# A change to a kernel

A Trainium2 kernel in raw Bass. Each change is traced through the code before it is run; then its result is given, and at the end why.

## The inputs

From the reference program:

~~~python
kernel_name = 'mk_metaformer_d1_conv_nhwc256_r4_3808c6'
~~~

The reference program's inputs, by name, type and shape:

~~~text
x: float32 [4, 32, 32, 64]
L0_conv_ln_g: float32 [64]
L0_conv_ln_b: float32 [64]
L0_conv_in_proj_w: float32 [256, 64]
L0_conv_conv_w: float32 [128, 4]
L0_conv_conv_b: float32 [128]
L0_conv_x_proj_w: float32 [36, 128]
L0_conv_dt_proj_w: float32 [128, 4]
L0_conv_dt_proj_b: float32 [128]
L0_conv_A_log: float32 [128, 16]
L0_conv_D: float32 [128]
L0_conv_out_proj_w: float32 [64, 128]
L0_conv_proj_w: float32 [64, 64]
L0_conv_proj_b: float32 [64]
L0_conv_skip_scale: float32 [1]
L0_ffn_gate_w: float32 [64, 8]
L0_ffn_gate_b: float32 [8]
L0_ffn_w1: float32 [8, 64, 256]
L0_ffn_b1: float32 [8, 256]
L0_ffn_w2: float32 [8, 256, 64]
L0_ffn_b2: float32 [8, 64]
~~~

## The kernel

This version passes the check below. Parts that the changes do not touch are left out, as marked.

~~~python
from contextlib import ExitStack
import concourse.bass as bass
from concourse import mybir
ALU = mybir.AluOpType
ACT = mybir.ActivationFunctionType
AX = mybir.AxisListType.X
F32 = mybir.dt.float32
BF16 = mybir.dt.bfloat16
I32 = mybir.dt.int32
P = 128
B, H, W, C = 4, 32, 32, 64
L = H * W
T = L // P
# ... lines 14 to 17 left out
HALF = 512
E, F = 8, 256
CAP = (B * L * 5 // 4 + E - 1) // E
ET = CAP // P
LN_C_EPS, LN_EPS = 1e-6, 1e-5
R_RES, R_PRB, R_ID, ROW = C, 2 * C, 2 * C + 1, 2 * C + 2
UNITS = [(b, 0, T) for b in range(B - 1)] + [(B - 1, 0, T // 2), (B - 1, T // 2, T // 2)]
# ... lines 25 to 31 stand in the diff
    def __init__(self, eng, sem, turn, steps):
        self.eng, self.sem, self.base, self.steps, self.n = eng, sem, turn * steps, steps, 0
    def __call__(self, ins):
        self.n += 1
        assert self.n <= self.steps
        ins.then_inc(self.sem, 1)
        self.eng.wait_ge(self.sem, self.base + self.n)
    def end(self):
        assert self.n == self.steps, (self.n, self.steps)
def metaformer_layer(nc, x, ln_g, ln_b, in_proj_w, conv_w, conv_b, x_proj_w, dt_proj_w, dt_proj_b, A_log,
                     D, out_proj_w, proj_w, proj_b, skip_scale, gate_w, gate_b, w1, b1, w2, b2, out):
    x_dram = x.rearrange("b h w c -> (b h w) c").rearrange("(b t p) c -> b p t c", b=B, p=P)
    out_rows = out.rearrange("b h w c -> (b h w) c")
    out_dram = out_rows.rearrange("(b t p) c -> b p t c", b=B, p=P)
    slots_dram = nc.dram_tensor("slots", (E * CAP, ROW), F32, kind="Internal").ap()
    bc_rows = nc.dram_tensor("bc_rows", (B, 2 * N, L), F32, kind="Internal").ap()
    with ExitStack() as ctx:
        def sb(name, shape, dt=F32):
            return ctx.enter_context(nc.sbuf_tensor(name, shape, dt))
        def sem(name):
            return ctx.enter_context(nc.semaphore(name))
        Bp = ctx.enter_context(nc.psum_tensor("Bp", [P, L], F32))
        Cp = ctx.enter_context(nc.psum_tensor("Cp", [P, L], F32))
        Yp = ctx.enter_context(nc.psum_tensor("Yp", [P, L], F32))
        M0 = ctx.enter_context(nc.psum_tensor("M0", [P, HALF], F32))
        M1 = ctx.enter_context(nc.psum_tensor("M1", [P, HALF], F32))
        ident = sb("ident", [P, P])
        tri = sb("tri", [P, P], BF16)
        ones = sb("ones", [P, P], BF16)
# ... lines 61 to 73 stand in the diff
        cb = sb("cb", [P, 1])
        xbc = sb("xbc", [2 * N, P])
        xdt = sb("xdt", [R, P])
        dtw = sb("dtw", [P, R])
# ... lines 78 to 85 left out
        gfold = sb("gfold", [C, C + 1])
        skcol = sb("skcol", [P, 1])
        cen = sb("cen", [C, C])
        sk = sb("sk", [C, C])
# ... lines 90 to 96 stand in the diff
        b1c = sb("b1c", [P, 2 * E])
        b2s = sb("b2s", [P, E, C])
        tapA = sb("tapA", [P, P])
        tapB = sb("tapB", [P, P])
# ... lines 101 to 106 left out
        PW = sb("PW", [C + 1, C])
        xs_in = sb("xs_in", [P, B, T, C])
# ... lines 109 to 111 left out
        du = sb("du", [P, 2, L])
        bcs = sb("bcs", [P, 2, L])
        fs = sb("fs", [P, 6, B * T])
        fz = sb("fz", [P, B, T, C])
        xnT = sb("xnT", [P, 3, L + 3])
        small = sb("small", [P, L], mybir.dt.uint8)
        tabs = sb("tabs", [P, L])
        trel = sb("trel", [P, L])
        te = sb("te", [P, L])
        dA = sb("dA", [P, 3, L])
        h = sb("h", [P, 3, L])
        prod = sb("prod", [P, 4, L])
        csb = sb("csb", [P, CSLOTS, L])
# ... lines 125 to 148 stand in the diff
            for d in dims:
                size *= d
            flat = buf[:, :, :].rearrange("p a l -> p (a l)")[:, start:start + size]
            names = "abcd"[:len(dims)]
# ... lines 153 to 158 left out
        squares = within(prod, 0, B * T, C)
        rows4 = within(h, 0, 4, ET, ROW)
        rows3 = within(csb, 0, 3, ET, ROW)
# ... lines 162 to 168 left out
        fin = within(dA, 2 * L, ET, C).bitcast(I32)
        x_first, x_rest = sem("x_first"), sem("x_rest")
        w_first, w_in, late_in = sem("w_first"), sem("w_in"), sem("late_in")
        pool_const, pool_init = sem("pool_const"), sem("pool_init")
        taps_done = sem("taps_done")
        bc_stored = sem("bc_stored")
        b_in = [sem(f"b_in{i}") for i in range(CSLOTS)]
        c_in = [sem(f"c_in{i}") for i in range(CSLOTS)]
        conv_tr, conv_ev, w_fold, w_tr, w_ev, w_mm, w_ready, aneg_done, a_exp = map(
            sem, "conv_tr conv_ev w_fold w_tr w_ev w_mm w_ready aneg_done a_exp".split())
        n_sum, n_mean, n_xm, n_sq, n_var, n_rstd, n_z = map(sem, "n_sum n_mean n_xm n_sq n_var n_rstd n_z".split())
        (f_tr, f_top, f_mx, f_xcr, f_mz, f_zr, f_silu, f_gate, f_bc, f_row, f_dt, f_am, f_abs, f_exp, f_one, f_ln, f_sq, f_less, f_high, f_pick, f_delta, f_du) = map(sem, (
             "f_tr f_top f_mx f_xcr f_mz f_zr f_silu f_gate f_bc f_row "
# ... lines 182 to 190 stand in the diff
        e_zero, e_tr, e_xT, e_up, e_h0, e_h1, e_dn, e_y, e_yo, e_dve, e_diff = map(sem, (
            "e_zero e_tr e_xT e_up e_h0 e_h1 e_dn e_y e_yo e_dve e_diff").split())
        def at(buf, b):
            return buf[:, b % 2, :]
        def at_half(buf, b, q):
            return buf[:, b % 2, q * HALF:(q + 1) * HALF]
        def at_tiles(buf, b):
            return buf[:, bass.ds(b, 1), :, :].rearrange("p b t c -> p (b t) c")
        def over(col, n):
            return col.unsqueeze(2).broadcast_to([P, col.shape[1], n])
        def first(b):
            return isinstance(b, int) and b == 0
        def last(v):
            return v == V - 1
        def span(v):
            return slice(UNITS[v][1] * P, (UNITS[v][1] + UNITS[v][2]) * P)
        def halves(v):
            return [q for q in range(2) if UNITS[v][1] <= 4 * q < UNITS[v][1] + UNITS[v][2]]
        def quads(v):
# ... lines 210 to 215 stand in the diff
        def bank(f, stage, q):
            if stage == "norm":
                return (M0, M1)[q][:, :]
            if stage == "rows":
                return (M1 if first(f) and q == 0 else M0)[:, :]
            if not first(f):
                return (M1 if (stage, q) == ("conv", 0) else M0)[:, :]
# ... lines 223 to 225 left out
        def _(sp):
            sp.dma_start(xs_in[:, 0], x_dram[0]).then_inc(x_first, 16)
            for dst, src in ((wi[:, :, :], in_proj_w.rearrange("(h p) c -> p h c", p=P)), (cw[:, :], conv_w),
                             (gcol[:, :], ln_g.unsqueeze(1)), (bcol[:, :], ln_b.unsqueeze(1)),
                             (cb[:, :], conv_b.unsqueeze(1))):
                sp.dma_start(dst, src).then_inc(w_first, 16)
# ... lines 232 to 239 left out
            sp.dma_start(xs_in[:, 1:B], x_dram[1:B].rearrange("b p t c -> p b t c")).then_inc(x_rest, 16)
            for dst, src in ((w1s[0:C, :, :], w1.rearrange("e c f -> c e f")),
                             (w2s[:, :, :, :], w2.rearrange("e (h f) c -> f e h c", h=2)),
                             (b2s[:, :, :], b2.unsqueeze(0).broadcast_to([P, E, C]))):
                sp.dma_start(dst, src).then_inc(late_in, 16)
            def store_rows(s):
                sp.wait_ge(f_row, 2 * s + 2)
                sp.dma_start(bc_rows[s], bcs[0:2 * N, s % 2, :]).then_inc(bc_stored, 16)
            def bring_B(v, n):
                k, b, c = N * v + n, UNITS[v][0], span(v)
                if k >= CSLOTS:
                    sp.wait_ge(s_mul, k - CSLOTS + 1)
                sp.dma_start(bsb[:, k % CSLOTS, c], bc_rows[b, n:n + 1, c].broadcast_to([P, c.stop - c.start])
                             ).then_inc(b_in[k % CSLOTS], 16)
            def bring_C(v, n):
                k, b, c = N * v + n, UNITS[v][0], span(v)
                if k >= CSLOTS:
# ... lines 257 to 262 stand in the diff
                bring_B(v, 0)
                bring_B(v, 1)
                for n in range(N):
                    bring_C(v, n)
                    if n + 2 < N:
# ... lines 268 to 273 stand in the diff
                             ).then_inc(e_in[e], 16)
        @block.gpsimd
        def _(pool):
            po = nc.gpsimd
            po.memset(ident[:, :], 0.0).then_inc(pool_init, 1)
            po.memset(tri[:, :], 1.0).then_inc(pool_init, 1)
# ... lines 280 to 294 stand in the diff
            pool.wait_ge(pool_init, 3)
            pool.wait_ge(fill_done, 1)
            po.affine_select(out=ident[:, :], in_=ident[:, :], compare_op=ALU.not_equal, fill=1.0, base=0,
                             pattern=[[-1, P]], channel_multiplier=1)
            po.iota(fill[:, R_ID:R_ID + 1].bitcast(I32), pattern=[[0, 1]], base=NOWHERE,
# ... lines 300 to 306 stand in the diff
            pool.wait_ge(fill_done, 2)
            po.dma_start(slots_dram.rearrange("(k p) r -> p k r", p=P),
                         fill[:, :].unsqueeze(1).broadcast_to([P, E * ET, ROW])).then_inc(b_sent, 16)
            def input_norm(k, b0, b1):
# ... lines 311 to 313 left out
                po.tensor_tensor(fs[:, 1, c], fs[:, 0, c], invC[:, 0:m], ALU.mult).then_inc(n_mean, 1)
                pool.wait_ge(n_mean, k + 1)
                po.tensor_tensor(z, xin, over(fs[:, 1, c], C), ALU.subtract).then_inc(n_xm, 1)
                pool.wait_ge(n_var, k + 1)
                link = Chain(pool, n_rstd, k, 3)
                link(po.tensor_tensor(fs[:, 3, c], fs[:, 2, c], in_scale[:, 0:m], ALU.mult))
                link(po.tensor_tensor(fs[:, 4, c], fs[:, 3, c], in_eps[:, 0:m], ALU.add))
                link(po.tensor_tensor(fs[:, 5, c], fs[:, 4, c], mhalf[:, 0:m], ALU.pow))
                link.end()
                po.tensor_tensor(z, z, over(fs[:, 5, c], C), ALU.mult).then_inc(n_z, 1)
            def scan(v, n):
# ... lines 325 to 329 left out
                po.tensor_tensor(prod[:, k % 4, c], h[:, k % 3, c], csb[:, k % CSLOTS, c], ALU.mult).then_inc(s_pP, 1)
            def front(f, n):
                if n == 13:
                    pool.wait_ge(f_ln, f + 1)
                    po.tensor_tensor(tabs[:, :], yt_free[:, :], tabs[:, :], ALU.subtract).then_inc(f_less, 1)
# ... lines 335 to 378 stand in the diff
                for k in range(ET):
                    po.indirect_dma_start(out_rows, bass.IndirectOffsetOnAxis(
                        ap=xe[e][:, k, R_ID:R_ID + 1].bitcast(I32), axis=0), yo[:, e % 2, k, :], None,
                        bounds_check=B * L - 1, oob_is_err=False).then_inc(e_out[e % 2], 16)
# ... lines 383 to 385 left out
        def _(act):
            ac = nc.scalar
            def act_set():
                ac.preload_act_table_set("natural_log_exp_and_others")
            def front(f, n):
                if n == 0:
                    if first(f):
                        act.wait_ge(w_first, 16 * 5)
                    for q in range(2):
                        act.wait_ge(f_tr, 2 * f + q + 1)
                        ac.activation(xnT[0:C, f % 3, 3 + q * HALF:3 + (q + 1) * HALF], bank(f, "norm", q)[0:C], ACT.Identity,
                                      bias=bcol[:, :], scale=gcol[:, :])
                        ac.activation(xnT[C:P, f % 3, 2 + q * HALF:2 + (q + 1) * HALF], bank(f, "norm", q)[0:C],
                                      ACT.Identity, bias=bcol[:, :], scale=gcol[:, :]).then_inc(f_top, 1)
                if first(f):
                    if n in (3, 4):
                        q = n - 3
                        act.wait_ge(f_mx, q + 1)
                        ins = ac.activation(u[:, 0, HB[q]], bank(f, "conv", q), ACT.Silu, bias=cb[:, :])
                        if q == 1:
                            ins.then_inc(f_silu, 1)
                    if n in (5, 6):
                        q = n - 5
                        act.wait_ge(f_mz, q + 1)
                        ins = ac.activation(sz[:, 0, HB[q]], bank(f, "gate", q), ACT.Silu)
# ... lines 411 to 414 left out
                else:
# ... lines 416 to 427 left out
                    if n == 7:
                        act.drain()
                        ac.activation(at(u, f), at(u, f), ACT.Silu).then_inc(f_silu, 1)
                        ac.activation(at(sz, f), at(sz, f), ACT.Silu).then_inc(f_gate, 1)
                        act_set()
                for q in range(2):
                    if n == (BC_ALONE if first(f) else 8 + q):
# ... lines 435 to 437 left out
                        ac.activation(bcs[:, f % 2, HB[q]], bank(f, "rows", q), ACT.Copy).then_inc(f_row, 1)
                if first(f) and n in (10, 11):
                    act.wait_ge(f_dt, n - 9)
                    ac.activation(tabs[:, HB[n - 10]], bank(f, "step", n - 10), ACT.Abs,
                                  bias=dtb[:, :]).then_inc(f_abs, 1)
                if first(f) and n == 11:
                    act.drain()
                    ac.activation(at(du, f), tabs[:, :], ACT.Exp, scale=-1.0).then_inc(f_exp, 1)
# ... lines 446 to 452 stand in the diff
                    ac.activation(tabs[:, HB[q]], bank(f, "step", q), ACT.Abs, bias=dtb[:, :])
                    ac.activation(trel[:, HB[q]], bank(f, "step", q), ACT.Relu, bias=dtb[:, :]).then_inc(f_am, 1)
                if not first(f) and n == 11:
                    act.drain()
                    if f >= 2:
                        act.wait_ge(s_mul, 16 * (f - 1))
                    ac.activation(at(du, f), tabs[:, :], ACT.Exp, scale=-1.0)
                    act.drain()
                    ac.activation(yt_free[:, :], at(du, f), ACT.Copy, bias=1.0)
                if not first(f) and n == 12:
# ... lines 463 to 469 stand in the diff
                    act.wait_ge(s_scan, k - 2)
                ac.activation(dA[:, k % 3, c], delta[:, c], ACT.Exp, scale=aneg[:, n:n + 1]).then_inc(s_dA, 1)
            def carry(n):
                k = N * CARRY + n
                act.wait_ge(s_scan, k + 1)
                ac.activation(hl[:, n:n + 1], h[:, k % 3, HALF - 1:HALF], ACT.Copy).then_inc(s_hl, 1)
            def inverse_root(o, nt):
                ac.activation(bs[:, o + 1, 0:nt], bs[:, o, 0:nt], ACT.Ln, scale=1.0 / C, bias=eps5[:, 0:1])
                act.drain()
                return ac.activation(bs[:, o + 2, 0:nt], bs[:, o + 1, 0:nt], ACT.Exp, scale=-0.5)
            def back(v, n):
                nt = UNITS[v][2]
                if n == 2:
                    act.wait_ge(b_op, v + 1)
                    ac.activation(sq[:, 0:nt, :], tiles(M0[:, 0:nt * C], C, nt), ACT.Square).then_inc(b_sq, 1)
                    if not last(v):
                        ac.activation(y2[:, 0:nt, :], tiles(M0[:, 0:nt * C], C, nt), ACT.Copy).then_inc(b_y2, 1)
# ... lines 487 to 492 stand in the diff
                    ac.activation(bT[:, HB[q]], M1[0:C + 1, :], ACT.Copy).then_inc(b_n2T, 1)
                if n in (8, 9) and n - 8 < nt // 4:
                    q = n - 8
                    act.wait_ge(b_tr3, quads(v) + q + 1)
                    ac.activation(bT[0:C, HB[q]], M1[0:C, :], ACT.Copy).then_inc(b_h3T, 1)
# ... lines 498 to 512 stand in the diff
                ac.activation(squares[:, b0 * T:b1 * T, :], fz[:, b0:b1].rearrange("p b t c -> p (b t) c"),
                              ACT.Square).then_inc(n_sq, 1)
            input_norm(0, 0, 1)
            for n in range(8):
                front(0, n)
            act.wait_ge(w_in, 16 * 13)
            ac.activation(aneg[:, :], alog[:, :], ACT.Exp).then_inc(a_exp, 1)
            input_norm(1, 1, B)
# ... lines 521 to 523 left out
            for v in range(V):
                act.wait_ge(f_delta, UNITS[v][0] + 1)
# ... lines 526 to 548 left out
            for e in range(E):
# ... lines 550 to 554 left out
                ac.activation(h1[:, e % 2, :], Yp[:, 0:CAP], ACT.Relu,
                              bias=b1c[:, 2 * e + 1:2 * e + 2]).then_inc(e_h1, 1)
# ... lines 557 to 559 left out
        def _(pe):
            te_ = nc.tensor
            idn = ident[:, :]
# ... lines 563 to 582 left out
            def front(f, n):
                if n == 0:
# ... lines 585 to 590 left out
                    for q in range(2):
                        for t in range(4):
                            ins = te_.transpose(bank(f, "norm", q)[0:C, t * P:(t + 1) * P], fz[:, f, 4 * q + t, :],
# ... lines 594 to 622 left out
                if n in (9, 10):
# ... lines 624 to 626 left out
                    else:
                        if q == 0:
                            pe.wait_ge(f_row, 2 * f + 2)
                        else:
                            pe.wait_ge(f_am, 2 * f - 1)
                    te_.matmul(bank(f, "step", q), wdt[:, :], at_half(u, f, q), start=True, stop=True).then_inc(f_dt, 1)
            def add_state(v, n):
                k, b = N * v + n, UNITS[v][0]
                if n == 0:
                    pe.wait_ge(b_yg, v)
                    pe.wait_ge(f_silu, b + 1)
                    for q in halves(v):
                        te_.matmul(Yp[:, HB[q]], diagD[:, :], at_half(u, b, q), start=True, stop=False,
                                   skip_group_check=True)
                pe.wait_ge(s_pP, k + 1)
                for q in halves(v):
                    ins = te_.matmul(Yp[:, HB[q]], idn, prod[:, k % 4, HB[q]], start=False, stop=(n == 15),
                                     skip_group_check=True)
                ins.then_inc(s_sum, 1)
            def back(v, n):
                b, t0, nt = UNITS[v]
                nq = nt // 4
                if n == 1:
                    for t in range(nt):
                        tok = 3 + (t0 + t) * P
                        te_.matmul(M0[:, t * C:(t + 1) * C], xnT[0:C, b % 3, tok:tok + P], sk[:, :], start=(t == 0),
                                   stop=False, skip_group_check=True)
                    pe.wait_ge(b_yg, v + 1)
                    for t in range(nt):
                        tok = (t0 + t) * P
                        ins = te_.matmul(M0[:, t * C:(t + 1) * C], yt[:, tok:tok + P], woT[:, :], start=False,
                                         stop=(t == nt - 1), skip_group_check=True)
                    ins.then_inc(b_op, 1)
                if n in (4, 5) and n - 4 < nq:
                    q = n - 4
                    if q == 0:
                        pe.wait_ge(b_n2, v + 1)
                    else:
                        pe.wait_ge(b_n2T, quads(v) + 1)
                    for t in range(4):
                        ins = te_.transpose(M1[0:C + 1, t * P:(t + 1) * P], n2[:, 4 * q + t, :], idn)
                    ins.then_inc(b_tr, 1)
                if n == 6:
                    pe.wait_ge(b_n2T, quads(v + 1))
                    for t in range(nt):
                        ins = te_.matmul(M1[:, t * C:(t + 1) * C], bT[:, t * P:(t + 1) * P], PW[:, :], start=True, stop=True)
                    ins.then_inc(b_pr, 1)
                if n in (8, 9) and n - 8 < nq:
                    q = n - 8
                    if q == 0:
                        pe.wait_ge(b_t1, v + 1)
# ... lines 678 to 684 stand in the diff
                    pe.wait_ge(b_h3T, quads(v + 1))
# ... lines 686 to 700 stand in the diff
            pe.wait_ge(w_fold, 1)
            other_weights()
            weight_products()
            for n in (9, 10, 8):
                front(0, n)
            for v in range(V):
                for n in range(16):
                    if v + 1 < B:
# ... lines 709 to 722 left out
            def turn(e):
# ... lines 724 to 726 left out
                for k in range(ET):
                    ins = te_.transpose(Bp[0:C, k * P:(k + 1) * P], xe[e][:, k, 0:C], idn)
                ins.then_inc(e_tr, 1)
            def up(e):
                pe.wait_ge(e_xT, e + 1)
                for k, dst in enumerate((Cp, Yp)):
                    if e:
                        pe.wait_ge((e_h0, e_h1)[k], e)
                    for c in (slice(0, HALF), slice(HALF, CAP)):
                        ins = te_.matmul(dst[:, c], w1s[:, e, k * P:(k + 1) * P], xT[:, e % 2, c], start=True,
                                         stop=True)
                    ins.then_inc(e_up, 1)
            def down(e):
# ... lines 740 to 743 left out
                for k in range(ET):
                    for i, hid in enumerate((h0, h1)):
                        ins = te_.matmul((M0, M1)[e % 2][:, k * C:(k + 1) * C], hid[:, e % 2, k * P:(k + 1) * P],
# ... lines 747 to 764 left out
        def _(dve):
            ve = nc.vector
            X = mybir.AxisListType.X
            def input_sum(k, c):
                dve.wait_ge((x_first, x_rest)[k], 16)
                ve.reduce_sum(fs[:, 0, c], xs_in[:, :, :, :].rearrange("p b t c -> p (b t) c")[:, c, :],
                              X).then_inc(n_sum, 1)
            def input_squares(k, c):
                dve.wait_ge(n_sq, k + 1)
                ve.reduce_sum(fs[:, 2, c], squares[:, c, :], X).then_inc(n_var, 1)
            def front(f, n):
                if n == 14:
                    if first(f):
                        dve.wait_ge(f_ln, 1)
# ... lines 779 to 786 stand in the diff
                    dve.wait_ge(f_high, f + 1)
                    if not first(f):
                        dve.wait_ge(s_dA, 16 * f)
                    ve.tensor_tensor(delta[:, :], trel[:, :], tabs[:, :], ALU.subtract).then_inc(f_delta, 1)
                    dve.wait_ge(f_delta, f + 1)
                    ve.tensor_tensor(Cp[:, :], delta[:, :], at(u, f), ALU.mult).then_inc(f_du, 1)
            def drive(v, n):
# ... lines 794 to 797 left out
                ve.tensor_tensor(Bp[:, :], Cp[:, :], bsb[:, k % CSLOTS, :], ALU.mult).then_inc(s_mul, 1)
# ... lines 799 to 823 left out
            def back(v, n):
                b, t0, nt = UNITS[v]
                c = span(v)
                if n == 0:
                    dve.wait_ge(s_sum, 16 * v + 16)
                    dve.wait_ge(f_gate, b + 1)
                    ve.tensor_tensor(yt[:, c], Yp[:, c], sz[:, b % 2, c], ALU.mult).then_inc(b_yg, 1)
                if n == 2:
                    dve.wait_ge(b_sq, v + 1)
                    ve.reduce_sum(bs[:, 0, 0:nt], sq[:, 0:nt, :], X).then_inc(b_var, 1)
                if n == 3 and last(v):
                    dve.wait_ge(b_rs, v + 1)
                    ve.tensor_tensor(n2[:, 0:nt, 0:C], tiles(M0[:, 0:nt * C], C, nt), over(bs[:, 2, 0:nt], C),
# ... lines 837 to 898 stand in the diff
            dve.wait_ge(w_first, 16 * 5)
            for k in range(TAPS):
                ins = ve.tensor_scalar(taps[:, k, :], wi[:, 0, :], cw[:, k:k + 1], None, ALU.mult)
            ins.then_inc(taps_done, 1)
            input_squares(0, one)
            dve.wait_ge(conv_tr, 1)
            for dst, src in ((tapA[:, :], Cp[:, 0:128]), (tapB[:, :], Cp[:, 128:256]), (wzT[:, :], Cp[0:C, 256:384])):
                ins = ve.tensor_copy(dst, src)
            ins.then_inc(conv_ev, 1)
            dve.wait_ge(w_in, 16 * 13)
            dve.wait_ge(pool_const, 1)
            ve.tensor_scalar(gfold[:, 0:C], ident[0:C, 0:C], gcol[:, :], None, ALU.mult)
            ve.tensor_copy(gfold[:, C:C + 1], bcol[:, :])
            ve.tensor_scalar(diagD[:, :], ident[:, :], Dcol[:, :], None, ALU.mult)
            ve.tensor_scalar(cgw[:, 0:C], ident[0:C, 0:C], -1.0 / C, None, ALU.add)
            ve.tensor_scalar(cen[:, :], ident[0:C, 0:C], -1.0 / C, None, ALU.add).then_inc(w_fold, 1)
            dve.wait_ge(w_fold, 1)
            ve.tensor_scalar(sk[:, :], cen[:, :], skcol[0:C, :], None, ALU.mult)
            input_sum(1, rest_of_x)
            dve.wait_ge(w_tr, 1)
            for dst, src in ((bcT[:, :, :], Bp[:, 384:416].unsqueeze(1).broadcast_to([P, 4, 2 * N])), (dtwT[:, :], Bp[0:R, 512:640]),
                             (pwT[:, :], Bp[0:C, 704:768]), (b1c[:, :], Bp[:, 768:784])):
                ins = ve.tensor_copy(dst, src)
            ins.then_inc(w_ev, 1)
# ... lines 923 to 929 stand in the diff
            for q in range(2):
                dve.wait_ge(f_abs, q + 1)
                ve.tensor_scalar(trel[:, HB[q]], bank(0, "step", q), dtb[:, :], 0.0, ALU.add, ALU.max)
            input_squares(1, rest_of_x)
            dve.wait_ge(f_exp, 1)
            ve.tensor_scalar(h[:, 0, :], at(du, 0), 1.0, None, ALU.add).then_inc(f_one, 1)
            dve.wait_ge(f_one, 1)
            ve.tensor_scalar(h[:, 1, :], h[:, 0, :], -1.0, None, ALU.add)
            ve.tensor_tensor(trel[:, :], trel[:, :], at(du, 0), ALU.add).then_inc(f_high, 1)
# ... lines 939 to 941 left out
            for v in range(V):
                dve.wait_ge(f_du, UNITS[v][0] + 1)
# ... lines 944 to 957 left out
            for e in range(E):
                link = Chain(dve, e_dve, e, 4)
# ... lines 960 to 999 left out
~~~

## The check

Each version is built for the chip and then run in the instruction-level simulator with its race detector on. The run must end, and the outputs must be finite and agree with the reference within bounds. A version can fail by a data race, a semaphore race, a deadlock, NaN or inf, wrong values, a read of memory that it has not written, or a refusal by the build. The simulator fills memory that was never written with NaN and refuses most reads of bytes that still belong to an earlier tile.

## Change 1, to the kernel above

~~~diff
--- before.py
+++ after.py
@@ -25,7 +25,6 @@
 V = len(UNITS)
 CARRY = V - 2
 NOWHERE = 1 << 20
-CG_W = C + E
 BC_ALONE = 16
 CSLOTS = 4
 class Chain:
@@ -61,13 +60,12 @@
         revc = sb("revc", [P, T, E])
         revi = sb("revi", [P, T, E], I32)
         ids = sb("ids", [P, B, T], I32)
-        resets = sb("resets", [P, E, T + 1])
         mhalf = sb("mhalf", [P, B * T])
         invC = sb("invC", [P, B * T])
-        zero = sb("zero", [P, T], I32)
         in_scale = sb("in_scale", [P, B * T])
         in_eps = sb("in_eps", [P, B * T])
         eps5 = sb("eps5", [P, T])
+        edge = sb("edge", [P, 1])
         gcol = sb("gcol", [C, 1])
         bcol = sb("bcol", [C, 1])
         cw = sb("cw", [P, TAPS])
@@ -90,7 +88,8 @@
         diagD = sb("diagD", [P, P])
         gw = sb("gw", [C, E])
         gb = sb("gb", [P, E])
-        cgw = sb("cgw", [C, CG_W])
+        cgw = sb("cgw", [C, C])
+        ggw = sb("ggw", [C, E])
         w1s = sb("w1s", [P, E, F])
         w2s = sb("w2s", [P, E, 2, C])
         b1r = sb("b1r", [2 * E, P])
@@ -125,24 +124,18 @@
         bsb = sb("bsb", [P, CSLOTS, L])
         yt = sb("yt", [P, L])
         yt_free = yt
-        bs = sb("bs", [P, 28, T])
+        bs = sb("bs", [P, 25, T])
         y2 = sb("y2", [P, T, C])
         sq = sb("sq", [P, T, C])
-        cg = sb("cg", [P, T, CG_W])
+        cg = sb("cg", [P, T, C])
         hl = sb("hl", [P, N])
         n2 = sb("n2", [P, T, C + 1])
         bT = sb("bT", [C + 1, L])
-        rows = sb("rows", [P, T, ROW])
-        lgm = sb("lgm", [P, T, E])
-        lgb = sb("lgb", [P, T, E])
-        ld = sb("ld", [P, T, E])
+        rows_ = sb("rows_", [P, 2, T, ROW])
         lex = sb("lex", [P, T, E])
-        lrev = sb("lrev", [P, T, E])
-        lpo = sb("lpo", [P, T, E])
-        oh = sb("oh", [P, E, T + 1], BF16)
-        before = sb("before", [P, E, T + 1], BF16)
-        chosen = sb("chosen", [P, T], I32)
-        slot = sb("slot", [P, T], I32)
+        oh = sb("oh", [P, E, T], BF16)
+        earlier = sb("earlier", [P, E, T], BF16)
+        slot = sb("slot", [P, 2, T], I32)
         fill = sb("fill", [P, ROW])
         def within(buf, start, *dims):
             size = 1
@@ -182,9 +175,10 @@
              "f_dt f_am f_abs f_exp f_one f_ln f_sq f_less f_high f_pick f_delta f_du").split())
         s_mul, s_dA, s_scan, s_pP, s_sum, s_hl = map(sem, "s_mul s_dA s_scan s_pP s_sum s_hl".split())
         (b_yg, b_op, b_sq, b_y2, b_var, b_rs, b_n2, b_tr, b_n2T, b_pr, b_t1, b_tr3, b_h3T, b_lg, b_cg, b_var3, b_rs3,
-         b_lgb, b_h3, b_ld, b_ex, b_oh, b_pos, b_idx, b_dve, b_dve2, b_dve3, b_res, b_sent) = map(sem, (
+         b_lgt, b_h3, b_ld, b_ex, b_oh, b_base, b_acc, b_pos, b_prb, b_ids, b_idx, b_dve, b_dve2, b_dve3, b_res,
+         b_sent) = map(sem, (
              "b_yg b_op b_sq b_y2 b_var b_rs b_n2 b_tr b_n2T b_pr b_t1 b_tr3 b_h3T b_lg b_cg b_var3 b_rs3 "
-             "b_lgb b_h3 b_ld b_ex b_oh b_pos b_idx b_dve b_dve2 b_dve3 b_res b_sent").split())
+             "b_lgt b_h3 b_ld b_ex b_oh b_base b_acc b_pos b_prb b_ids b_idx b_dve b_dve2 b_dve3 b_res b_sent").split())
         fill_done = sem("fill_done")
         e_in = [sem(f"e_in{e}") for e in range(E)]
         e_out = [sem(f"e_out{i}") for i in range(2)]
@@ -210,6 +204,12 @@
             return sum(UNITS[i][2] // 4 for i in range(v))
         def sent(v):
             return 16 + 16 * sum(UNITS[i][2] for i in range(v))
+        def rows(v):
+            return rows_[:, v % 2]
+        def work(i, nt):
+            return M0[:, i * T * E:i * T * E + nt * E].rearrange("p (t e) -> p t e", e=E)
+        def column(i, nt):
+            return M0[:, 6 * T * E + i * T:6 * T * E + i * T + nt]
         def tiles(psum, n, k=T):
             return psum.rearrange("p (t c) -> p t c", t=k)[:, :, 0:n]
         HB = [slice(0, HALF), slice(HALF, L)]
@@ -257,6 +257,10 @@
                     sp.wait_ge(s_pP, k - CSLOTS + 1)
                 sp.dma_start(csb[:, k % CSLOTS, c], bc_rows[b, N + n:N + n + 1, c].broadcast_to([P, c.stop - c.start])
                              ).then_inc(c_in[k % CSLOTS], 16)
+            def store_residual(v):
+                b, t0, nt = UNITS[v]
+                sp.wait_ge(b_t1, v + 1)
+                sp.dma_start(out_dram[b, :, t0:t0 + nt, :], rows(v)[:, 0:nt, R_RES:R_RES + C]).then_inc(b_res, 16)
             store_rows(0)
             for v in range(V):
                 sp.wait_ge(bc_stored, 16 * (UNITS[v][0] + 1))
@@ -268,6 +272,9 @@
                         bring_B(v, n + 2)
                     if n == 12 and v + 1 < B:
                         store_rows(v + 1)
+                    if n == 11 and v:
+                        store_residual(v - 1)
+            store_residual(V - 1)
             sp.wait_ge(b_sent, sent(V))
             for e in range(E):
                 sp.dma_start(xe[e], slots_dram[e * CAP:(e + 1) * CAP, :].rearrange("(k p) r -> p k r", p=P)
@@ -280,15 +287,14 @@
             po.memset(ones[:, :], 1.0)
             po.memset(mhalf[:, :], -0.5)
             po.memset(invC[:, :], 1.0 / C)
-            po.memset(zero[:, :], 0)
+            po.memset(edge[:, :], 255.0)
+            po.memset(earlier[:, :, :], 0.0)
             po.memset(in_scale[:, :], (1.0 + LN_EPS) / C)
             po.memset(in_eps[:, :], LN_C_EPS * LN_EPS)
             po.memset(eps5[:, :], LN_EPS)
-            po.memset(resets[:, :, :], 1.0)
             po.memset(last1[:, :], 0.0)
             po.memset(n2[:, :, C:C + 1], 1.0)
             po.memset(xnT[:, :, 0:3], 0.0)
-            po.memset(oh[:, :, 0:1], 0.0)
             po.memset(fill[:, :], 0.0).then_inc(fill_done, 1)
             po.iota(revi[:, :, :], pattern=[[0, T], [-1, E]], base=E, channel_multiplier=0)
             po.iota(ids[:, :, :], pattern=[[L, B], [P, T]], base=0, channel_multiplier=1).then_inc(pool_init, 1)
@@ -300,7 +306,6 @@
                     channel_multiplier=0).then_inc(fill_done, 1)
             po.affine_select(out=tri[:, :], in_=tri[:, :], compare_op=ALU.is_gt, fill=0.0, base=0,
                              pattern=[[1, P]], channel_multiplier=-1)
-            po.memset(resets[:, :, 0:1], 0.0)
             po.memset(last1[:, C:C + 1], 1.0)
             po.tensor_copy(revc[:, :, :], revi[:, :, :]).then_inc(pool_const, 1)
             pool.wait_ge(pool_const, 1)
@@ -335,44 +340,39 @@
                     po.tensor_tensor(trel[:, :], trel[:, :], at(du, f), ALU.add).then_inc(f_high, 1)
             def back(v, n):
                 b, t0, nt = UNITS[v]
-                if n == 4 and not last(v):
-                    pool.wait_ge(b_y2, v + 1)
-                    pool.wait_ge(b_rs, v + 1)
-                    po.tensor_tensor(n2[:, 0:nt, 0:C], y2[:, 0:nt, :], over(bs[:, 2, 0:nt], C), ALU.mult).then_inc(b_n2, 1)
-                if n == 13 and not last(v):
-                    pool.wait_ge(b_cg, quads(v + 1))
-                    pool.wait_ge(b_rs3, v + 1)
-                    po.tensor_tensor(lgm[:, 0:nt, :], cg[:, 0:nt, C:CG_W], over(bs[:, 12, 0:nt], E), ALU.mult)
-                    pool.drain()
-                    po.tensor_tensor(lgb[:, 0:nt, :], lgm[:, 0:nt, :], gb[:, :].unsqueeze(1).broadcast_to([P, nt, E]),
-                                     ALU.add).then_inc(b_lgb, 1)
-                if n == 14 and not last(v):
-                    po.tensor_copy(rows[:, 0:nt, R_ID:R_ID + 1].bitcast(I32), ids[:, b, t0:t0 + nt].unsqueeze(2))
-                    po.tensor_tensor(rows[:, 0:nt, 0:C], cg[:, 0:nt, 0:C], over(bs[:, 12, 0:nt], C),
-                                     ALU.mult).then_inc(b_h3, 1)
-                if n == 16:
-                    pool.wait_ge(b_idx, v + 1)
-                    po.tensor_tensor(slot[:, 0:nt], chosen[:, 0:nt], zero[:, 0:nt], ALU.add)
-                    pool.wait_ge(b_h3, v + 1)
-                    pool.drain()
-                    for t in range(nt):
-                        po.indirect_dma_start(slots_dram[:, :], bass.IndirectOffsetOnAxis(ap=slot[:, t:t + 1], axis=0),
-                                              rows[:, t, :], None, bounds_check=last_slot,
-                                              oob_is_err=False).then_inc(b_sent, 16)
-                    po.dma_start(out_dram[b, :, t0:t0 + nt, :], rows[:, 0:nt, R_RES:R_RES + C]).then_inc(b_res, 16)
+                if n == 13:
+                    if v:
+                        m = UNITS[v - 1][2]
+                        pool.wait_ge(b_pos, v)
+                        po.tensor_tensor(earlier[:, :, 0:m], earlier[:, :, 0:m], oh[:, :, 0:m], ALU.add).then_inc(b_acc, 1)
+                    if v >= 2:
+                        pool.wait_ge(b_sent, sent(v - 1))
+                    po.tensor_copy(rows(v)[:, 0:nt, R_ID:R_ID + 1].bitcast(I32),
+                                   ids[:, b, t0:t0 + nt].unsqueeze(2)).then_inc(b_ids, 1)
+            def scatter(v, t0, t1):
+                pool.wait_ge(b_idx, v + 1)
+                pool.wait_ge(b_h3, v + 1)
+                pool.wait_ge(b_prb, v + 1)
+                for t in range(t0, t1):
+                    po.indirect_dma_start(slots_dram[:, :], bass.IndirectOffsetOnAxis(ap=slot[:, v % 2, t:t + 1], axis=0),
+                                          rows(v)[:, t, :], None, bounds_check=last_slot,
+                                          oob_is_err=False).then_inc(b_sent, 16)
             last_slot = po.to_reg(E * CAP - 1)
             input_norm(0, 0, 1)
             input_norm(1, 1, B)
             for v in range(V):
                 for n in range(16):
+                    if v >= 2 and n < UNITS[v - 2][2] // 2:
+                        scatter(v - 2, 2 * n, 2 * n + 2)
                     if v:
                         back(v - 1, n)
                     if v + 1 < B:
                         front(v + 1, n)
                     scan(v, n)
-                if v:
-                    back(v - 1, 16)
-            back(V - 1, 16)
+            scatter(V - 2, 0, UNITS[V - 2][2])
+            for n in range(16):
+                back(V - 1, n)
+            scatter(V - 1, 0, UNITS[V - 1][2])
             pool.wait_ge(b_res, 16 * V)
             for e in range(E):
                 pool.wait_ge(e_yo, e + 1)
@@ -446,7 +446,9 @@
                 if first(f) and n == 12:
                     act.wait_ge(f_one, 1)
                     ac.activation(tabs[:, :], h[:, 0, :], ACT.Ln).then_inc(f_ln, 1)
-                    ac.activation(te[:, :], at(du, f), ACT.Square, scale=0.5 ** 0.5).then_inc(f_sq, 1)
+                    ac.activation(te[:, :], at(du, f), ACT.Square, scale=0.5 ** 0.5)
+                    ac.activation(small[:, :], at(du, f), ACT.Relu, scale=-255.0 * 1024.0,
+                                  bias=edge[:, :]).then_inc(f_sq, 1)
                 if not first(f) and n in (10, 11):
                     q = n - 10
                     act.wait_ge(f_dt, 2 * f + q + 1)
@@ -463,7 +465,9 @@
                     act.drain()
                     ac.activation(tabs[:, :], yt_free[:, :], ACT.Ln)
                     ac.activation(yt_free[:, :], yt_free[:, :], ACT.Copy, bias=-1.0).then_inc(f_ln, 1)
-                    ac.activation(te[:, :], at(du, f), ACT.Square, scale=0.5 ** 0.5).then_inc(f_sq, 1)
+                    ac.activation(te[:, :], at(du, f), ACT.Square, scale=0.5 ** 0.5)
+                    ac.activation(small[:, :], at(du, f), ACT.Relu, scale=-255.0 * 1024.0,
+                                  bias=edge[:, :]).then_inc(f_sq, 1)
             def decay(v, n):
                 k, c = N * v + n, span(v)
                 if k >= 3:
@@ -487,6 +491,11 @@
                 if n == 3:
                     act.wait_ge(b_var, v + 1)
                     inverse_root(0, nt).then_inc(b_rs, 1)
+                    if not last(v):
+                        act.drain()
+                        for t in range(nt):
+                            ins = ac.activation(n2[:, t, 0:C], y2[:, t, :], ACT.Copy, scale=bs[:, 2, t:t + 1])
+                        ins.then_inc(b_n2, 1)
                 if n in (5, 6) and n - 5 < nt // 4:
                     q = n - 5
                     act.wait_ge(b_tr, quads(v) + q + 1)
@@ -498,15 +507,25 @@
                 if n in (10, 11) and n - 10 < nt // 4:
                     q = n - 10
                     act.wait_ge(b_lg, quads(v) + q + 1)
-                    src = tiles(M1[:, 0:4 * CG_W], CG_W, 4)
-                    ac.activation(sq[:, 4 * q:4 * q + 4, :], src[:, :, 0:C], ACT.Square)
+                    src = tiles(M1[:, 0:4 * C], C, 4)
+                    ac.activation(sq[:, 4 * q:4 * q + 4, :], src, ACT.Square)
                     ac.activation(cg[:, 4 * q:4 * q + 4, :], src, ACT.Copy).then_inc(b_cg, 1)
                 if n == 13:
                     act.wait_ge(b_var3, v + 1)
                     inverse_root(10, nt).then_inc(b_rs3, 1)
+                    if not last(v):
+                        act.drain()
+                        if v >= 2:
+                            act.wait_ge(b_sent, sent(v - 1))
+                        for t in range(nt):
+                            ins = ac.activation(rows(v)[:, t, 0:C], cg[:, t, :], ACT.Copy, scale=bs[:, 12, t:t + 1])
+                        ins.then_inc(b_h3, 1)
                 if n == 15:
                     act.wait_ge(b_ld, v + 1)
-                    ac.activation(lex[:, 0:nt, :], ld[:, 0:nt, :], ACT.Exp).then_inc(b_ex, 1)
+                    ac.activation(lex[:, 0:nt, :], work(3, nt), ACT.Exp).then_inc(b_ex, 1)
+                    act.wait_ge(b_oh, v + 1)
+                    ac.activation(bs[:, 23, 0:nt], bs[:, 21, 0:nt], ACT.Copy, scale=-float(CAP),
+                                  bias=float(E * CAP)).then_inc(b_base, 1)
             ac.preload_act_table(ACT.Silu)
             def input_norm(k, b0, b1):
                 act.wait_ge(n_xm, k + 1)
@@ -678,7 +697,7 @@
                     else:
                         pe.wait_ge(b_h3T, quads(v) + 1)
                     for t in range(4):
-                        ins = te_.transpose(M1[0:C, t * P:(t + 1) * P], rows[:, 4 * q + t, R_RES:R_RES + C], idn)
+                        ins = te_.transpose(M1[0:C, t * P:(t + 1) * P], rows(v)[:, 4 * q + t, R_RES:R_RES + C], idn)
                     ins.then_inc(b_tr3, 1)
                 if n in (10, 11) and n - 10 < nq:
                     q = n - 10
@@ -686,15 +705,31 @@
                     if q == 1:
                         pe.wait_ge(b_cg, quads(v) + 1)
                     for t in range(4):
-                        ins = te_.matmul(M1[:, t * CG_W:(t + 1) * CG_W], bT[0:C, (4 * q + t) * P:(4 * q + t + 1) * P],
+                        ins = te_.matmul(M1[:, t * C:(t + 1) * C], bT[0:C, (4 * q + t) * P:(4 * q + t + 1) * P],
                                          cgw[:, :], start=True, stop=True)
                     ins.then_inc(b_lg, 1)
+                if n == 12:
+                    if v + 2 < B:
+                        pe.wait_ge(f_am, 2 * (v + 2))
+                    for t in range(nt):
+                        ins = te_.matmul(M0[:, t * E:(t + 1) * E], bT[0:C, t * P:(t + 1) * P], ggw[:, :], start=True,
+                                         stop=True)
+                    ins.then_inc(b_lgt, 1)
                 if n == 15:
                     pe.wait_ge(b_oh, v + 1)
-                    te_.matmul(M1[:, T * E:2 * T * E], tri[:, :], oh[:, :, 1:T + 1], start=True, stop=False,
-                               skip_group_check=True)
-                    te_.matmul(M1[:, T * E:2 * T * E], ones[:, :], before[:, :, 0:T], start=False, stop=True,
-                               skip_group_check=True).then_inc(b_pos, 1)
+                    rank = M1[:, T * E:2 * T * E].rearrange("p (e t) -> p e t", e=E)
+                    te_.matmul(rank[:, :, 0:nt], tri[:, :], oh[:, :, 0:nt], start=True, stop=False, skip_group_check=True)
+                    for t in range(nt - 1):
+                        ins = te_.matmul(rank[:, :, t + 1:nt], ones[:, :],
+                                         oh[:, :, t:t + 1].broadcast_to([P, E, nt - 1 - t]), start=False,
+                                         stop=(v == 0 and t == nt - 2), skip_group_check=True)
+                    if v:
+                        pe.wait_ge(b_acc, v)
+                        for t in range(T):
+                            ins = te_.matmul(rank[:, :, 0:nt], ones[:, :],
+                                             earlier[:, :, t:t + 1].broadcast_to([P, E, nt]), start=False,
+                                             stop=(t == T - 1), skip_group_check=True)
+                    ins.then_inc(b_pos, 1)
             conv_weights()
             for n in range(7):
                 front(0, n)
@@ -779,8 +814,6 @@
                         ve.tensor_tensor(tabs[:, :], h[:, 1, :], tabs[:, :], ALU.subtract).then_inc(f_less, 1)
                     dve.wait_ge(f_less, f + 1)
                     dve.wait_ge(f_sq, f + 1)
-                    ve.tensor_scalar(small[:, :], at(du, f), 2.0 ** -10, None, ALU.is_lt)
-                    dve.drain()
                     ve.copy_predicated(tabs[:, :], small[:, :], te[:, :]).then_inc(f_pick, 1)
                 if n == 15:
                     dve.wait_ge(f_pick, f + 1)
@@ -837,62 +870,50 @@
                                      ALU.mult).then_inc(b_n2, 1)
                 if n == 7:
                     dve.wait_ge(b_pr, v + 1)
-                    dve.wait_ge(b_sent, sent(v))
-                    if v:
-                        dve.wait_ge(b_res, 16 * v)
-                    ve.tensor_tensor(rows[:, 0:nt, R_RES:R_RES + C], tiles(M1[:, 0:nt * C], C, nt),
+                    if v >= 2:
+                        dve.wait_ge(b_sent, sent(v - 1))
+                        dve.wait_ge(b_res, 16 * (v - 1))
+                    ve.tensor_tensor(rows(v)[:, 0:nt, R_RES:R_RES + C], tiles(M1[:, 0:nt * C], C, nt),
                                      xs_in[:, b, t0:t0 + nt, :], ALU.add).then_inc(b_t1, 1)
                 if n == 12:
                     dve.wait_ge(b_cg, quads(v + 1))
                     ve.reduce_sum(bs[:, 10, 0:nt], sq[:, 0:nt, :], X).then_inc(b_var3, 1)
-                if n == 13 and v == CARRY:
-                    ve.memset(oh[:, :, nt + 1:T + 1], 0.0)
+                if n == 13:
+                    link = Chain(dve, b_dve, v, 3)
+                    dve.wait_ge(b_lgt, v + 1)
+                    dve.wait_ge(b_rs3, v + 1)
+                    link(ve.tensor_tensor(work(1, nt), work(0, nt), over(bs[:, 12, 0:nt], E), ALU.mult))
+                    link(ve.tensor_tensor(work(2, nt), work(1, nt), gb[:, :].unsqueeze(1).broadcast_to([P, nt, E]), ALU.add))
+                    link(ve.tensor_reduce(bs[:, 20, 0:nt], work(2, nt), X, ALU.max))
+                    link.end()
+                    ve.tensor_tensor(work(3, nt), work(2, nt), over(bs[:, 20, 0:nt], E), ALU.subtract).then_inc(b_ld, 1)
                 if n == 14:
+                    link = Chain(dve, b_dve2, v, 2)
+                    dve.wait_ge(b_ld, v + 1)
+                    link(ve.scalar_tensor_tensor(work(4, nt), work(3, nt), 0.0, revc[:, 0:nt, :], ALU.is_equal, ALU.mult))
+                    link(ve.tensor_reduce(bs[:, 21, 0:nt], work(4, nt), X, ALU.max))
+                    link.end()
+                    if v:
+                        dve.wait_ge(b_acc, v)
+                    ve.tensor_tensor(oh[:, :, 0:nt].rearrange("p e t -> p t e"), work(4, nt),
+                                     over(bs[:, 21, 0:nt], E), ALU.is_equal).then_inc(b_oh, 1)
                     if last(v):
-                        dve.wait_ge(b_rs3, v + 1)
-                        ve.tensor_tensor(lgm[:, 0:nt, :], cg[:, 0:nt, C:CG_W], over(bs[:, 12, 0:nt], E), ALU.mult)
-                        dve.drain()
-                        ve.tensor_tensor(lgb[:, 0:nt, :], lgm[:, 0:nt, :], gb[:, :].unsqueeze(1).broadcast_to([P, nt, E]),
-                                         ALU.add).then_inc(b_lgb, 1)
-                    link = Chain(dve, b_dve, v, 3)
-                    dve.wait_ge(b_lgb, v + 1)
-                    link(ve.tensor_reduce(bs[:, 20, 0:nt], lgb[:, 0:nt, :], X, ALU.max))
-                    ve.tensor_tensor(ld[:, 0:nt, :], lgb[:, 0:nt, :], over(bs[:, 20, 0:nt], E), ALU.subtract).then_inc(b_ld, 1)
-                    dve.wait_ge(b_ld, v + 1)
-                    link(ve.scalar_tensor_tensor(lrev[:, 0:nt, :], ld[:, 0:nt, :], 0.0, revc[:, 0:nt, :], ALU.is_equal,
-                                                 ALU.mult))
-                    link(ve.tensor_reduce(bs[:, 21, 0:nt], lrev[:, 0:nt, :], X, ALU.max))
-                    link.end()
-                    link = Chain(dve, b_dve2, v, 2)
-                    link(ve.tensor_tensor(oh[:, :, 1:nt + 1].rearrange("p e t -> p t e"), lrev[:, 0:nt, :],
-                                          over(bs[:, 21, 0:nt], E), ALU.is_equal))
-                    ve.tensor_tensor_scan(before[:, :, :].rearrange("p e t -> p (e t)"),
-                                          resets[:, :, :].rearrange("p e t -> p (e t)"),
-                                          oh[:, :, :].rearrange("p e t -> p (e t)"), 0.0, ALU.mult,
-                                          ALU.add).then_inc(b_oh, 1)
-                    dve.wait_ge(b_oh, v + 1)
-                    link(ve.tensor_copy(oh[:, :, 0:1], before[:, :, T:T + 1]))
-                    link.end()
-                    if last(v):
-                        ve.tensor_tensor(rows[:, 0:nt, 0:C], cg[:, 0:nt, 0:C], over(bs[:, 12, 0:nt], C),
+                        ve.tensor_tensor(rows(v)[:, 0:nt, 0:C], cg[:, 0:nt, :], over(bs[:, 12, 0:nt], C),
                                          ALU.mult).then_inc(b_h3, 1)
                 if n == 15:
+                    link = Chain(dve, b_dve3, v, 5)
                     dve.wait_ge(b_ex, v + 1)
-                    link = Chain(dve, b_dve3, v, 7)
                     link(ve.reduce_sum(bs[:, 22, 0:nt], lex[:, 0:nt, :], X))
-                    link(ve.reciprocal(rows[:, 0:nt, R_PRB:R_PRB + 1], bs[:, 22, 0:nt].unsqueeze(2)))
-                    if last(v):
-                        ve.tensor_copy(rows[:, 0:nt, R_ID:R_ID + 1].bitcast(I32), ids[:, b, t0:t0 + nt].unsqueeze(2))
-                    link(ve.tensor_scalar(bs[:, 23, 0:nt], bs[:, 21, 0:nt], -float(CAP), float(E * CAP), ALU.mult, ALU.add))
+                    ve.reciprocal(rows(v)[:, 0:nt, R_PRB:R_PRB + 1], bs[:, 22, 0:nt].unsqueeze(2)).then_inc(b_prb, 1)
                     dve.wait_ge(b_pos, v + 1)
-                    link(ve.tensor_tensor(lpo[:, 0:nt, :], M1[:, T * E:2 * T * E].rearrange("p (e t) -> p t e", e=E)[:, 0:nt],
-                                          oh[:, :, 1:nt + 1].rearrange("p e t -> p t e"), ALU.mult))
-                    link(ve.reduce_sum(bs[:, 24, 0:nt], lpo[:, 0:nt, :], X))
-                    link(ve.tensor_scalar(bs[:, 25, 0:nt], bs[:, 24, 0:nt], float(CAP), float(2 * E * CAP), ALU.is_ge,
-                                          ALU.mult))
-                    link(ve.tensor_tensor(bs[:, 26, 0:nt], bs[:, 24, 0:nt], bs[:, 23, 0:nt], ALU.add))
+                    link(ve.tensor_tensor(work(5, nt), M1[:, T * E:2 * T * E].rearrange("p (e t) -> p t e", e=E)[:, 0:nt],
+                                          oh[:, :, 0:nt].rearrange("p e t -> p t e"), ALU.mult))
+                    link(ve.reduce_sum(column(0, nt), work(5, nt), X))
+                    link(ve.tensor_scalar(bs[:, 24, 0:nt], column(0, nt), float(CAP), float(2 * E * CAP), ALU.is_ge, ALU.mult))
+                    dve.wait_ge(b_base, v + 1)
+                    link(ve.tensor_tensor(column(1, nt), column(0, nt), bs[:, 23, 0:nt], ALU.add))
                     link.end()
-                    ve.tensor_tensor(chosen[:, 0:nt], bs[:, 26, 0:nt], bs[:, 25, 0:nt], ALU.add).then_inc(b_idx, 1)
+                    ve.tensor_tensor(slot[:, v % 2, 0:nt], column(1, nt), bs[:, 24, 0:nt], ALU.add).then_inc(b_idx, 1)
             one, rest_of_x = slice(0, T), slice(T, B * T)
             ve.memset(w1s[C:P, :, :], 0.0)
             input_sum(0, one)
@@ -923,7 +944,7 @@
             dve.wait_ge(w_mm, 1)
             ve.tensor_copy(wdt[:, :], Bp[:, 0:P])
             ve.tensor_copy(woT[:, :], Bp[:, 640:704])
-            ve.tensor_copy(cgw[:, C:CG_W], Bp[0:C, 848:848 + E])
+            ve.tensor_copy(ggw[:, :], Bp[0:C, 848:848 + E])
             ve.tensor_copy(PW[:, :], Bp[0:C + 1, 784:784 + C]).then_inc(w_ready, 1)
             dve.wait_ge(a_exp, 1)
             ve.tensor_scalar(aneg[:, :], aneg[:, :], -1.0, None, ALU.mult).then_inc(aneg_done, 1)
~~~

### Trace

1. Hunks in order.
   - Constants: `CG_W` goes.
   - SBUF: `resets`, `zero`, `lgm`, `lgb`, `ld`, `lrev`, `lpo`, `before`, `chosen` go. `edge`, `ggw`, `earlier`, `rows_` (two slots) and a two-slot `slot` come. `bs`, `cg`, `oh` shrink.
   - Semaphores: `b_lgb` goes; `b_lgt`, `b_base`, `b_acc`, `b_prb`, `b_ids` come.
   - Helpers: `work(i)` and `column(i)` lie in PSUM bank M0.
   - SP: `store_residual` replaces the Pool store of the residual.
   - Pool: constants change; `back` keeps n == 13 only; `scatter` is new.
   - ACT: `small` by Relu, `n2`, `rows` h3, `lex` from M0, `b_base`.
   - PE: gate logits into M0 at n == 12; `rank` built by many matmuls.
   - DVE: the gate chain in M0 over n = 13, 14, 15; `ggw` evacuated.

2. Sizes. `work(5)` ends at column 384, and `column(1,8)` covers 392..399, inside the 512 columns of the bank. `bs` rows go up to 24, within 25. UNITS are (0,0,8), (1,0,8), (2,0,8), (3,0,4), (3,4,4), so V is 5. SBUF growth is a second `rows_` slot, 8·130·4 = 4160 bytes. Nine removed tiles and narrower ones offset part or all of it. This closes.

3. Operand rules. Could a DVE instruction take two PSUM inputs? `work(1)` pairs `work(0)` with `bs`, `work(2)` pairs with `gb`, and `work(4)` pairs `work(3)` with `revc`. `work(5)` pairs M1 with `oh`, and `column(1)` pairs with `bs`. Each has one PSUM tensor input, and PSUM outputs are F32. The Trainium skill's PSUM page permits that. No Pool line touches PSUM.

4. `small`. ACT computes Relu(255 − 255·1024·e), positive where e < 2^-10. Near the edge it may round to 0 and leave the other branch in use, which is a small numerical matter. `edge` is set by Pool before `pool_const`. DVE waits for that before the later `f_one`, and ACT waits for `f_one` at first use. This closes.

5. Rank arithmetic. For v = 0, `tri` gives earlier partitions in the same t, and each t adds its total to t+1..7. For v ≥ 1, `earlier` holds the sum of previous one-hot arrays. Pool adds after `b_pos >= v`. PE waits `b_acc >= v`, and DVE overwrites `oh` only after `b_acc >= v`. With m = 4 at v = 4, only the four columns unit 3 wrote are added. Counts in `earlier` are at most 4, exact in BF16. The start flag clears the bank's bits once, and the remaining matmuls overwrite or accumulate correctly. This closes.

6. M0 after the step stage. PE at n == 12 waits `f_am` 2·(v+2): for v = 0 that is 4, both halves of front 2. For v = 2 and later no front is running. The next PE writer is front norm or `back(v+1,1)`, or `down(0)` after the last unit. In trips 1 to 4, `add_state(v,0)` waits `b_yg >= v`, issued on DVE after the previous n == 15 chain, but it comes after the `sk` matmuls of `back(v-1,1)`. Before each `back(v,1)` with v ≥ 1 the order rests on left-out PE lines, since its first `sk` matmul precedes `pe.wait_ge(b_yg, v + 1)`. That point stays open.

7. M0 between ACT and DVE. DVE ends n == 13 with `work(3)` and `b_ld`. At n == 14 DVE waits `b_ld` and runs `work(4)` from `work(3)`, reading and writing M0. ACT at n == 15 does `act.wait_ge(b_ld, v + 1)` and then reads `work(3, nt)` from M0 into `lex`. Is there anything holding ACT until DVE leaves n == 14? The wait on `b_oh` comes after the `lex` line, and `b_dve2` is waited on DVE alone. For unit 4 at the end, the printed `back` lines leave ACT nothing after `b_rs3` except the `b_ld` wait. Both engines are then released by the same increment, and both access one bank over the same partitions. The Trainium skill's page on PSUM states that ScalarE and VectorE on one bank × quadrant at once raise a collision, read against read included. At n == 15 `b_ex` orders DVE after `lex`, but n == 14 has no such wait. This is a finding.

8. `rows` id column. Pool at n == 13 does `po.tensor_copy(rows(v)[..., R_ID...])` with `.then_inc(b_ids, 1)`. The consumer is `scatter`, whose DMA reads `rows(v)[:, t, :]`, id included. Its waits are `b_idx`, `b_h3` and `b_prb`; no printed line waits on `b_ids`. The removed block had `pool.drain()` between copy and DMA.
   Does another chain cover it? For units 0 to 2, much Pool work with round trips through `s_pP` stands between. For unit 4 the order is `back(4,13)`, then `scatter(4)`. `b_idx` = 5 descends from `b_pos` = 5, which descends from `b_acc` = 4, and that increment precedes the copy. `b_h3` and `b_prb` are DVE work that does not follow the copy. So nothing orders the copy's completion before the DMA's read. A DMA's descriptors are consumed by SDMA engines, and the GPSIMD page says completion gates only what waits on the instruction's semaphore. This is a second unordered pair.

9. Slot reuse. `rows(v)` for v ≥ 2 is refilled after `b_sent >= sent(v-1)`, that is 16 + 16·(units 0..v−2), exactly the scatters of unit v−2. DVE also waits `b_res` 16·(v−1) before overwriting the residual. `slot` parity is covered, since DVE passes that `b_sent` wait at n == 7. The zero fill of `slots` is counted in the first 16 of `b_sent`, but no printed scatter waits on it directly. For unit 0 a hidden chain may cover it; `dve.wait_ge(b_sent, sent(v))` formerly did so at v = 0 and is now skipped for v < 2. Whether time or an order closes this is not shown, and it is a third candidate of the same kind.

10. Liveness. The `b_acc`, `b_pos`, `b_oh` cycle advances: `oh` for v needs `b_acc` v, which needs `b_pos` v from unit v−1. Scatter v−2 in trip v needs results of trip v−1. `Chain` counts are 3, 2 and 5, matching their links. No deadlock shows.

11. Weighing. Values and shapes hold, and the build has no visible objection. The M0 overlap of ACT `lex` with DVE n == 14 follows from one shared release. The id copy of unit 4 and the scatter DMA have no ordering, and the lost zero-fill wait points the same way. All three are unordered accesses to memory, so the first failure forecast is a data race, a PSUM bank conflict among the candidates.

Verdict before the run: it fails with a data race (chance of passing: 13 in 100).

### Result

The version failed with a data race.

~~~text
PsumBankConflict: PSUM bank conflict (core 0): DVE READ(M0) and the earlier Activation READ(M0) both use PSUM bank 6, partitions 0-31, and nothing orders them: the earlier instruction is Activation instruction #126 and engine DVE is only synchronized with Activation instructions through #117.
Prior Instruction I-1248 : ACT Activation wait:S[b_ld]>=1 out=[dt.float32@lex_set:[[64, 128], [1, 64]]] in=[dt.float32@M0_set+192:[[512, 128], [1, 64]], 0, 1, 0] func=ActivationFunctionType.Exp  update:S[b_ex]++1
Current Instruction I-2873 : DVE TensorScalarPtr wait:S[b_ld]>=1 out=[dt.float32@M0_set+256:[[512, 128], [1, 64]]] in=[dt.float32@M0_set+192:[[512, 128], [1, 64]], 0, dt.float32@revc_set:[[64, 128], [1, 64]]] op0=AluOpType.is_equal reverse0=False op1=AluOpType.mult reverse1=False apply_transpose=False is_tensor_scalar_addr=False is_scalar_tensor_tensor=True is_tensor_tensor_scan=False negate_second_output=False  update:S[b_dve2]++1
~~~

## Trying a fix

Step 7 found it: I-1248 (`lex`) and I-2873 (`work(4)`), both released by `b_ld`>=1, read M0, bank 6; DVE knows Activation only through #117, not #126. `lex` needs `b_oh`. Steps 6, 8 and 9 point to other missing waits, as do uncounted `b_sent` increments.

~~~diff
--- before.py
+++ after.py
@@ -261,4 +261,5 @@
                 b, t0, nt = UNITS[v]
                 sp.wait_ge(b_t1, v + 1)
+                sp.wait_ge(b_res, 16 * v)
                 sp.dma_start(out_dram[b, :, t0:t0 + nt, :], rows(v)[:, 0:nt, R_RES:R_RES + C]).then_inc(b_res, 16)
             store_rows(0)
@@ -354,4 +355,6 @@
                 pool.wait_ge(b_h3, v + 1)
                 pool.wait_ge(b_prb, v + 1)
+                pool.wait_ge(b_ids, v + 1)
+                pool.wait_ge(b_sent, sent(v))
                 for t in range(t0, t1):
                     po.indirect_dma_start(slots_dram[:, :], bass.IndirectOffsetOnAxis(ap=slot[:, v % 2, t:t + 1], axis=0),
@@ -522,7 +525,6 @@
                         ins.then_inc(b_h3, 1)
                 if n == 15:
-                    act.wait_ge(b_ld, v + 1)
+                    act.wait_ge(b_oh, v + 1)
                     ac.activation(lex[:, 0:nt, :], work(3, nt), ACT.Exp).then_inc(b_ex, 1)
-                    act.wait_ge(b_oh, v + 1)
                     ac.activation(bs[:, 23, 0:nt], bs[:, 21, 0:nt], ACT.Copy, scale=-float(CAP),
                                   bias=float(E * CAP)).then_inc(b_base, 1)
@@ -608,4 +610,6 @@
                     if f >= 3:
                         pe.wait_ge(b_idx, f - 2)
+                    if f >= 3:
+                        pe.wait_ge(b_idx, f - 2)
                     for q in range(2):
                         for t in range(4):
@@ -667,4 +671,5 @@
                 nq = nt // 4
                 if n == 1:
+                    pe.wait_ge(b_idx, v)
                     for t in range(nt):
                         tok = 3 + (t0 + t) * P
~~~

`b_oh` follows DVE's last M0 access of n == 14, and `b_ex` holds its n == 15 ones, so `lex` has the bank alone; DVE issues `b_oh` at n == 14, before it waits on `b_ex` at n == 15, so no cycle arises. The scatter waits order the fill, the ids and the counts; `b_res` is counted in turn, and `b_idx` frees M0 for PE. Left-out PE and DVE order is the remaining risk, as is a hidden second fault; passing is likelier than not. Chance of passing: 72 in 100.

The patched version passed the check.

The run confirms the patch as a whole; it was not run on a chip. Taking `b_oh` before `lex` cures the fault and keeps the gate chain in M0. It gives up `lex` running beside DVE's n == 14 work. A DVE wait on `b_ex` ahead of `work(4)` would order the same pair; it was not run, and the loops that would show it free of a deadlock are left out. No run tested the `b_idx`, `b_ids` or `b_sent` waits alone. The one added at `f >= 3` repeats the identical wait that stands just above it in the diff, so it adds no order.

## Why change 1 failed

The Trainium skill's PSUM page forbids ScalarE and VectorE to access one bank over the same partitions at the same time, two reads included. Before the change both engines read `ld` in SBUF, where no bank rule applies. On a chip that page reports an error and wrong data for ScalarE-read with VectorE-read when they overlap in time; here the overlap is possible, not certain.

The trace in hindsight. Step 7 decided it. It took unit 4 as its example; the message shows unit 0 (`b_ld>=1`, 64 columns); the missing order is the same for every unit.

Step 9 claims too much when it takes `b_sent >= sent(v-1)` to mean exactly the scatters up to unit v−2. In the trip that runs `back(v, n)`, Pool issues `scatter(v - 1)` ahead of its own wait at n == 13 on the same `b_sent`. Nothing printed orders those increments after the earlier scatters, so they can fill the count before an earlier scatter has landed. Its claim that `slot` parity is covered rests on the same wait.

Steps 6, 8 and 9 left doubts that the first result does not settle, since the run stopped first. The patched version adds a wait for each: `pe.wait_ge(b_idx, v)` before the `sk` matmuls into M0, and `pool.wait_ge(b_ids, v + 1)` and `pool.wait_ge(b_sent, sent(v))` in `scatter`. It also adds `sp.wait_ge(b_res, 16 * v)` before each residual store. Whether a missing `b_idx`, `b_ids` or `b_sent` wait alone would fail was not run. Step 6 rested on left-out PE lines.

To carry over. When an intermediate moves from SBUF to PSUM, list every engine that accesses its bank and check that any two accesses by different engines to one 32-partition quadrant of that bank, reads included, are ordered.
